# A change to a kernel

A Trainium2 kernel in raw Bass. Each change is traced through the code before it is run; then its result is given, and at the end why.

## The inputs

From the reference program:

~~~python
kernel_name = 'mk_adj_resnorm_d1_adj_r2_1de125'
_drawn_inputs = setup_inputs
def setup_inputs(seed: int=0):
    np.random.seed(seed)
    _w = jnp.asarray
    def _rec_inputs():
        import jax
        import jax.numpy as jnp
        _gk = jax.random.key(seed)
        x = -0.0005207 + 1.001 * jax.random.normal(jax.random.fold_in(_gk, 1), (2048, 256), jnp.float32)
        _a = jax.random.bernoulli(jax.random.fold_in(_gk, 2), 0.0078125, (2048, 2048))
        adj = _a.astype(jnp.int32)
        return (x, adj)
    x, adj = _rec_inputs()
    def _L0_gnn_setup():
        import jax, jax.numpy as jnp
        import numpy as np
        N = 2048
        STATE_DIM = 256
        OUTPUT_DIM = 256
        N_STEPS = 5
        W_STD = 0.02
        def _lin_params(key, out_dim, in_dim):
            W = jax.random.normal(key, (out_dim, in_dim), dtype=jnp.float32) * W_STD
            b = jnp.zeros((out_dim,), dtype=jnp.float32)
            return (W, b)
        key = jax.random.key(seed)
        ks = jax.random.split(key, 10)
        prop_state = jax.random.normal(ks[0], (N, STATE_DIM), dtype=jnp.float32)
        A = jax.random.randint(ks[1], (N, N), 0, 2, dtype=jnp.int64)
        in_W, in_b = _lin_params(ks[2], STATE_DIM, STATE_DIM)
        out_W, out_b = _lin_params(ks[3], STATE_DIM, STATE_DIM)
        r_W, r_b = _lin_params(ks[4], STATE_DIM, 3 * STATE_DIM)
        z_W, z_b = _lin_params(ks[5], STATE_DIM, 3 * STATE_DIM)
        h_W, h_b = _lin_params(ks[6], STATE_DIM, 3 * STATE_DIM)
        o1_W, o1_b = _lin_params(ks[7], STATE_DIM, STATE_DIM)
        o2_W, o2_b = _lin_params(ks[8], OUTPUT_DIM, STATE_DIM)
        return {'prop_state': prop_state, 'A': A, 'in_W': in_W, 'in_b': in_b, 'out_W': out_W, 'out_b': out_b, 'r_W': r_W, 'r_b': r_b, 'z_W': z_W, 'z_b': z_b, 'h_W': h_W, 'h_b': h_b, 'o1_W': o1_W, 'o1_b': o1_b, 'o2_W': o2_W, 'o2_b': o2_b}
    _L0_gnn_all = _L0_gnn_setup()
    _L0_gnn_in = {k: v for k, v in _L0_gnn_all.items() if k in ('in_W', 'in_b', 'out_W', 'out_b', 'r_W', 'r_b', 'z_W', 'z_b', 'h_W', 'h_b', 'o1_W', 'o1_b', 'o2_W', 'o2_b')}
    del _L0_gnn_all
    return {'x': x, 'adj': adj, 'L0_gnn_in_W': _L0_gnn_in['in_W'], 'L0_gnn_in_b': _L0_gnn_in['in_b'], 'L0_gnn_out_W': _L0_gnn_in['out_W'], 'L0_gnn_out_b': _L0_gnn_in['out_b'], 'L0_gnn_r_W': _L0_gnn_in['r_W'], 'L0_gnn_r_b': _L0_gnn_in['r_b'], 'L0_gnn_z_W': _L0_gnn_in['z_W'], 'L0_gnn_z_b': _L0_gnn_in['z_b'], 'L0_gnn_h_W': _L0_gnn_in['h_W'], 'L0_gnn_h_b': _L0_gnn_in['h_b'], 'L0_gnn_o1_W': _L0_gnn_in['o1_W'], 'L0_gnn_o1_b': _L0_gnn_in['o1_b'], 'L0_gnn_o2_W': _L0_gnn_in['o2_W'], 'L0_gnn_o2_b': _L0_gnn_in['o2_b']}
def setup_inputs(seed=0):
    import zlib
    import numpy as np
    out = dict(_drawn_inputs(seed))
    spreads = {'L0_gnn_in_b': (0.0, 0.1),
     'L0_gnn_out_b': (0.0, 0.1),
     'L0_gnn_r_b': (0.0, 0.8),
     'L0_gnn_z_b': (0.0, 0.8),
     'L0_gnn_h_b': (0.0, 0.797),
     'L0_gnn_o1_b': (0.0, 0.1),
     'L0_gnn_o2_b': (0.0, 0.1)}
    factors = {'L0_gnn_r_W': 8.0}
    for name, (base, spread) in spreads.items():
        noise = np.random.default_rng([zlib.crc32(name.encode()), seed]).standard_normal(out[name].shape)
        drawn = base * np.exp(spread * noise) if base else spread * noise
        out[name] = jnp.asarray(drawn.astype(out[name].dtype))
    for name, factor in factors.items():
        out[name] = (out[name] * factor).astype(out[name].dtype)
    return out
~~~

## The kernel

This version passes the check below. Parts that the changes do not touch are left out, as marked.

~~~python
import concourse.bass as bass
from concourse import mybir
from contextlib import ExitStack
F32 = mybir.dt.float32
F16 = mybir.dt.float16
F8 = mybir.dt.float8e4
I32 = mybir.dt.int32
U32 = mybir.dt.uint32
ACT = mybir.ActivationFunctionType
ALU = mybir.AluOpType
AX = mybir.AxisListType.X
RMAX = bass.bass_isa.ReduceOp.max
RADD = bass.bass_isa.ReduceOp.add
P = 128
N = 2048
D = 256
STEPS = 5
FT = D // P
JT = N // P
CW = 512
CH = N // CW
JC = CW // P
KT = 3 * FT
GD = 3 * D
GT = GD // P
# ... lines 26 to 28 left out
LAST = STEPS - 1
TOP = 2.0 ** 14
# ... lines 31 to 33 left out
LN_EPS = 1e-5
NEWTON = 3
PASSES = ((0, 0), (0, 1), (1, 0))
# ... lines 37 to 40 left out
Y_PLACE = {"y11": Y11, "y21": Y21, "y22": Y22, "t1": YT1, "t2": YT2, "t3": YT3, "t4": YT4}
PAIR_TILES = ((0, 0), (0, 1), (1, 1), (1, 0))
PAIR_ORDER = ((0, 1, 2, 3), (1, 2, 0, 3), (1, 2, 0, 3))
RS_ORDER = ("y11", "y22", "t12", "t3", "y21", "t4")
TURN_ORDER = {False: (0, 1, 2, 3), True: (0, 1, 3, 2)}
TJOBS = [(d, m) for d in range(2) for m in range(PAIRS)]
RING_A = 11
# ... lines 48 to 53 stand in the diff
    with ctx:
        def sb(name, shape, dt):
            return ctx.enter_context(nc.sbuf_tensor(name, shape, dt))
        def sem(name):
            return ctx.enter_context(nc.semaphore(name))
        def need(eng, s, value):
            if value > 0:
                eng.wait_ge(s, value)
# ... lines 62 to 86 left out
        state_t = sb("state_t", [P, FT, N], F32)
        sop_words = sb("sop_words", [P, NX * CW], F32)
        sop = sop_words[:, :].bitcast(F16).rearrange("p (o s n) -> p o s n", o=NX, s=2)
        split = sop_words[:, 0:4 * CW].bitcast(F16).rearrange("p (c s f n) -> p c s f n", c=2, s=2, f=FT)
        wss = sb("wss", [P, 4, 2, GD // 2], F16)
        w16 = sb("w16", [P, KT, 2, GD], F16)
        o16 = sb("o16", [P, FT, 2, 2 * D], F16)
# ... lines 94 to 98 left out
        hid = pq_words[:, 0:FT * CW].rearrange("p (k n) -> p k n", k=FT)
        hid16 = pq_words[:, FT * CW:slot_words].bitcast(F16).rearrange("p (k s n) -> p k s n", k=FT, s=2)
# ... lines 101 to 119 left out
        r_buf = tmp[:, 0:2 * CW].rearrange("p (f n) -> p f n", f=FT)
        z_buf = tmp[:, 2 * CW:4 * CW].rearrange("p (f n) -> p f n", f=FT)
        h_buf = tmp[:, 4 * CW:6 * CW].rearrange("p (f n) -> p f n", f=FT)
        rs16 = tmp[:, 6 * CW:8 * CW].bitcast(F16).rearrange("p (s f n) -> p s f n", s=2, f=FT)
# ... lines 124 to 136 left out
        bias_sb = sb("bias_sb", [P, 12], F32)
# ... lines 138 to 144 left out
        ln_mv = sb("ln_mv", [P, 2 * JC, 2], F32)
        ln_t = sb("ln_t", [P, 6, 2 * JC], F32)
        PX, SIG, PW, OMG, OMGP, UG, UO1, UO2, OM1, OM2, T0, T1, SIGX = [scal[:, i:i + 1] for i in range(13)]
        bank = [ctx.enter_context(nc.psum_tensor(f"bank{i}", [P, CW], F32)) for i in range(8)]
        bank_a, bank_b, bank_c, bank_e, bank_f = bank[0], bank[1], bank[2], bank[3], bank[7]
        gate_bank = bank[4:7]
# ... lines 151 to 186 left out
        s_c0, s_c1 = sem("s_c0"), sem("s_c1")
        s_act = sem("s_act")
        s_rs, s_rt, s_rsh, s_rsl = sem("s_rs"), sem("s_rt"), sem("s_rsh"), sem("s_rsl")
        s_keep, s_zh, s_new = sem("s_keep"), sem("s_zh"), sem("s_new")
        s_sph, s_spl = sem("s_sph"), sem("s_spl")
        s_ts, s_soph, s_sopl = sem("s_ts"), sem("s_soph"), sem("s_sopl")
        s_sfull, s_ssum, s_ssh, s_ssl = [sem(n) for n in ("s_sfull", "s_ssum", "s_ssh", "s_ssl")]
        s_turn = [[sem(f"s_turn{i}{b}") for b in range(2)] for i in range(3)]
        s_xs, s_xc, s_x22, s_xh, s_xl = sem("s_xs"), sem("s_xc"), sem("s_x22"), sem("s_xh"), sem("s_xl")
        s_o1, s_hid, s_hh, s_hl = sem("s_o1"), sem("s_hid"), sem("s_hh"), sem("s_hl")
# ... lines 197 to 202 stand in the diff
        def cols(c):
# ... lines 204 to 209 stand in the diff
            return g < 2 or t < LAST
        def y_order(t, g):
            if g == 0:
                return "y11", "y22", "t1", "t3", "t2", "y21", "t4"
# ... lines 214 to 231 left out
        def rs_before(n):
            t, c = n // CH, n % CH
            if t == 0:
                return FT * n
            pairs = 2 * (t - 1) + (1 if c >= 2 else 0)
            return FT * CH + len(RS_ORDER) * pairs + (FT * (c - 2) if t == LAST and c > 2 else 0)
# ... lines 238 to 247 left out
        def operand_block(xo, part, mm):
# ... lines 249 to 252 left out
            return 10 + 10 * part + 2 * (xo - XS1) + mm
        turn_blocks = (slice(0, 8), slice(8, 18), slice(18, 28))
# ... lines 255 to 262 left out
        def wait_turned(eng, f, n):
            for part in ((1, 2) if f else (0,)):
                for b in range(2):
                    need(eng, s_turn[part][b], 16 * turns(n, b))
        def p0_bank(c, f):
# ... lines 268 to 276 stand in the diff
        def final_split_at(c):
            return CH + (0, 1, 4)[c]
        def turned(t, c):
            return {1: (c - 1, 0), 2: (c - 1, 1)} if t == 0 and c > 0 else {}
# ... lines 281 to 285 left out
        def store_rows(sp, c):
            for h in range(2):
                if c < 2 or (c == CH - 1 and h == 0):
                    sp.wait_ge(s_norm, JC * min(c, 2) + 2 * h + 2)
                else:
                    sp.wait_ge(s_norm_a, 2 * h + 2 if c == 2 else JC + 2)
# ... lines 292 to 295 left out
        def _(sp):
# ... lines 297 to 303 left out
            sp.dma_start(bias_sb[:, :], bias).then_inc(s_bias, 16)
# ... lines 305 to 316 left out
            for k in range(2 * JT):
# ... lines 318 to 323 left out
                if k in (11, 15, 19, 23):
                    f, part = (k - 11) // 8, (k - 11) // 4 % 2
                    ns = slice(part * N // 2, (part + 1) * N // 2)
                    sp.dma_start(state_t[:, f, ns], x_t[f * P:(f + 1) * P, ns]).then_inc(s_xt[f], 16)
# ... lines 328 to 391 left out
            for t in range(1, STEPS):
# ... lines 393 to 395 left out
                for at in range(4 * (t - 1) + 1, 4 * t + 1):
                    if at == 4 * LAST - 1:
                        sp.wait_ge(s_gate, GT * (CH * LAST + 2))
# ... lines 399 to 413 left out
        def _(pool):
# ... lines 415 to 441 left out
            pool.wait_ge(s_b2, 16)
            for c in range(CH):
                pool.wait_ge(s_xr[c % 2], 16 * (c // 2 + 1))
# ... lines 445 to 450 stand in the diff
                for k in range(FT):
                    act.wait_ge(s_fold, 3 * d + k + 1)
                    nc.scalar.copy(fold[:, FT * d + k, 0:CW], bank[FT * d + k][:, :])
                act.wait_ge(s_fold, 3 * d + 3)
                nc.scalar.copy(fold[:, FT * d:FT * d + FT, CW:GD],
                               bank[4 + d][:, :].rearrange("p (k m) -> p k m", k=FT)).then_inc(s_fev, 1)
            def cast_first_row():
                half_n = N // 2
                act.wait_ge(s_row0, 16)
                nc.scalar.activation(a8[:, 0, 0:half_n], stage[:, 0, 0:half_n], ACT.Copy,
                                     accum_out=mx[:, 5:6], saturate=False).then_inc(s_cast0, 1)
                act.wait_ge(s_adj[0], 16)
                nc.scalar.activation(a8[:, 0, half_n:], stage[:, 0, half_n:], ACT.Copy,
# ... lines 464 to 483 left out
            def split_hi(c, at, new, scale=SIGX):
# ... lines 485 to 490 left out
                if at == split_at(LAST, 2):
                    act.wait_ge(s_o1, FT)
                if at == split_at(LAST, 3):
                    act.wait_ge(s_o1, 2 * FT)
                nc.scalar.activation(split[:, c % 2, 0, :, :], state_t[:, :, cols(c)], ACT.Identity, scale=scale) \
                    .then_inc(s_sph, 1)
            def state_hi(t, p):
                act.wait_ge(s_new, FT * (CH * (t - 1) + 2 * p + 2))
                act.wait_ge(s_gate, GT * pair_at(t, p))
# ... lines 500 to 503 left out
                nc.scalar.activation(sop[:, YT1:, 0, :], state_sums_at, ACT.Identity, scale=SIGX).then_inc(s_soph, 1)
# ... lines 505 to 507 left out
            def rows_hi(n, f):
# ... lines 509 to 512 left out
                if f == 0:
                    act.wait_ge(s_new, state_done(at, 0))
# ... lines 515 to 519 left out
                    nc.scalar.activation(turn[:, 0:4 * P], new[:, 0, :], ACT.Identity, scale=SIGX).then_inc(s_xh, 1)
# ... lines 521 to 523 left out
            def rows_hi_x22(n):
                c = turn_chunk(n)
                act.wait_ge(s_new, state_done(n - n % CH + c, 1))
                nc.scalar.activation(turn_slots[turn_slot(n)][:, 8 * P:10 * P].rearrange("p (m n) -> p m n", m=2),
                                     state_t[:, 1, cols(c)].rearrange("p (m e n) -> p e m n", m=2, e=2)[:, 1],
                                     ACT.Identity, scale=SIGX).then_inc(s_x22, 1)
            def rows_hi_sums(n):
                act.wait_ge(s_xs, n + 1)
                act.wait_ge(s_x22, n + 1)
                nc.scalar.activation(turn_slots[turn_slot(n)][:, 10 * P:18 * P], row_sum_words(n), ACT.Identity,
                                     scale=SIGX).then_inc(s_xh, 1)
            def gate_act(n, gi):
                dst = (r_buf, z_buf, h_buf)[gi // FT]
                act.wait_ge(s_gate, GT * n + gi + 1)
                if gi < 2 * FT:
                    need(act, s_new, FT * n if n > CH and n % CH == 2 else FT * n + gi % FT - 1)
                nc.scalar.activation(dst[:, gi % FT, :], gate_bank[gi % 3][:, :],
                                     ACT.Tanh if gi >= 2 * FT else ACT.Sigmoid,
                                     bias=bias_sb[:, 4 + gi:5 + gi], scale=UG).then_inc(s_act, 1)
            def reset_hi(n, f):
                act.wait_ge(s_rs, FT * n + f + 1)
                nc.scalar.activation(rs16[:, 0, f, :], r_buf[:, f, :], ACT.Identity, scale=SIGX).then_inc(s_rsh, 1)
            def seed(n, c, gi):
                need(act, s_act, GT * n if n == CH * LAST + 2 and gi < 3 else GT * n + gi - 2)
                if n == CH * LAST + 2 and gi == 0:
                    act.wait_ge(s_hid, FT + 1)
                if n == CH * LAST + 2 and gi in (1, 2):
                    act.wait_ge(s_y, JC + (4 if gi == 1 else 2))
                nc.scalar.activation(gate_bank[gi % 3][:, :], deg[:, 0, cols(c)], ACT.Identity,
                                     scale=vdeg[:, 0, gi:gi + 1]).then_inc(s_c0, 1)
# ... lines 554 to 560 stand in the diff
                    elif c < CH - 1:
                        seed(n + 1, c + 1, gi - 3)
                    if gi < FT:
                        reset_hi(n, gi)
# ... lines 565 to 568 left out
                    if t < LAST and c == CH - 1 and gi == 4:
                        rows_hi(n, 0)
                    if n == 0 and gi == 2:
                        state_weight_hi()
                    if t == 0 and gi == 3 and c + 1 < CH:
                        split_hi(c + 1, split_at(t, c + 1), 0)
                    if t > 0 and c % 2 == 0 and gi == 2:
# ... lines 576 to 589 stand in the diff
                    nc.scalar.activation(hid[:, m, :], hidden_bank(c, m)[:, :], ACT.Tanh,
                                         bias=bias_sb[:, 10 + m:11 + m], scale=UO1).then_inc(s_hid, 1)
            def copy_p1(t, g):
                act.wait_ge(s_p1, 4 * (t - 1) + g + 1)
                need(act, s_yl, y_before(t, g))
                if g == 2:
                    act.wait_ge(s_new, FT * pair_at(t, 0) + 1)
                if g == 0 and t > 1:
                    act.wait_ge(s_new, FT * pair_at(t - 1, 1) + 1)
                nc.scalar.copy(sum_1, bank_a[:, :]).then_inc(s_sum1, 1)
            def y_hi(t, g, name):
# ... lines 601 to 621 left out
                act.wait_ge(s_gate, GT * (CH * t + (0 if g < 2 else 2)))
                if paired(t, g) and g % 2 and name == y_order(t, g)[0]:
                    act.wait_ge(s_sopl, 2 * pair_index(t, g // 2) + 2)
                nc.scalar.activation(y_dst(t, g, name)[:, 0, :], src, ACT.Copy, scale=PSC).then_inc(s_yh, 1)
# ... lines 626 to 628 left out
            def group(t, g):
# ... lines 630 to 651 left out
            def pair_seed(t, p, gate, s):
# ... lines 653 to 663 left out
                row, scale = pair_term(p, gate, s, 0)
# ... lines 665 to 675 left out
            def pair_act(t, p, gate, i):
# ... lines 677 to 684 left out
                nc.scalar.activation(h_pair[s] if gate == 2 else slot, slot, ACT.Tanh if gate == 2 else ACT.Sigmoid,
                                     bias=bias_sb[:, 4 + gi:5 + gi], scale=UG).then_inc(s_act, 1)
            def pair_reset_hi(t, p, name):
                n, sums = pair_at(t, p), 4 * pair_index(t, p)
                if name in ("y11", "y22", "y21"):
                    tile = {"y11": 0, "y22": 2, "y21": 3}[name]
                    act.wait_ge(s_rs, FT * n + tile + 1)
                    src, dst = r_pair[:, tile, :], rs_at[name][:, 0, :]
                elif name == "t12":
                    act.wait_ge(s_rt, sums + 3)
                    src, dst = rs_sums_12, rs_t12[:, :, 0, :]
                elif name == "t3":
                    act.wait_ge(s_rt, sums + 2)
                    src, dst = sum_v, rs_t3[:, 0, :]
                else:
                    act.wait_ge(s_rt, sums + 4)
                    src, dst = r_pair[:, 1, :], rs_at["t4"][:, 0, :]
# ... lines 702 to 741 left out
            for k in range(JT + 1, 2 * JT):
                cast_rows(k)
                if JT + 3 <= k < JT + 3 + CH:
                    c = k - JT - 3
                    act.wait_ge(s_dg, c + 1)
                    nc.scalar.copy(deg[:, 0, cols(c)], bank[p0_bank(1, 1)][:, :]).then_inc(s_deg_in, 1)
# ... lines 748 to 753 left out
            def degrees_even(c):
                act.wait_ge(s_dg, CH + c + 1)
                nc.scalar.copy(deg[:, 1, cols(c)], bank[4 + c][:, :]).then_inc(s_deg_even, 1)
# ... lines 757 to 771 left out
            for t in range(1, STEPS):
# ... lines 773 to 780 left out
                if t < LAST:
# ... lines 782 to 785 left out
                    group(t, 2)
                    state_hi(t, 1)
                    group(t, 3)
                    pair_gates(t, 1)
                else:
                    split_hi(0, final_split_at(0), CH * t + 2, SIG)
                    split_hi(1, final_split_at(1), CH * t + 2, SIG)
                    group(t, 2)
                    split_hi(2, split_at(t, 2), CH * t)
# ... lines 795 to 810 stand in the diff
            def link(ins):
                chain[0] += 1
                ins.then_inc(s_sc, 1)
                dve.wait_ge(s_sc, chain[0])
            for i, (lo, hi) in enumerate(X_PARTS):
                dve.wait_ge(s_x[i], 16)
                last = nc.vector.tensor_reduce(mx[:, 7 + i:8 + i], x_nat[:, lo:hi, :],
                                               mybir.AxisListType.XY, ALU.max, apply_absolute_value=True)
            link(last)
# ... lines 820 to 822 left out
            link(nc.vector.tensor_scalar(PX.bitcast(U32), T0.bitcast(U32), EXP_BITS, None, ALU.bitwise_and))
# ... lines 824 to 834 left out
            for d in range(2):
# ... lines 836 to 840 left out
                nc.vector.scalar_tensor_tensor(v_part[:, d, :], gw[:, FT * d + 1, :],
                                               bias_sb[:, FT * d + 1:FT * d + 2], v_part[:, d, :],
                                               ALU.mult, ALU.add).then_inc(s_vpart, 1)
# ... lines 844 to 856 left out
            def split_raw(done, dst, src, scale):
                nc.vector.tensor_scalar(dst[0], src, scale, None, ALU.mult).then_inc(s_wh, 1)
                dve.wait_ge(s_wh, done)
                nc.vector.scalar_tensor_tensor(dst[1], src, scale, dst[0], ALU.mult, ALU.subtract).then_inc(s_wl, 1)
# ... lines 861 to 894 left out
            def make_diag(d):
# ... lines 896 to 898 left out
                for j in range(JT):
                    last = nc.vector.tensor_scalar(diag[d][:, j, :], ident[:, :], degc[:, d, j:j + 1], None, ALU.mult)
# ... lines 901 to 905 left out
            for d in range(2):
                for m in range(GT):
                    part = v_part[:, d, feat(m)]
                    last = nc.vector.scalar_tensor_tensor(part, v_sum[:, d, feat(m)], 1.0, ident[:, :],
# ... lines 910 to 1010 left out
            def update(n, c, f):
                k = FT * n + f + 1
                dve.wait_ge(s_act, GT * n + 4 + f + 1)
                nc.vector.tensor_tensor(z_buf[:, f, :], z_buf[:, f, :], h_buf[:, f, :], ALU.mult).then_inc(s_zh, 1)
                dve.wait_ge(s_zh, k)
                dve.wait_ge(s_keep, k)
                nc.vector.tensor_tensor(state_t[:, f, cols(c)], z_buf[:, f, :], r_buf[:, f, :], ALU.subtract) \
                    .then_inc(s_new, 1)
            def gates(t, c):
# ... lines 1020 to 1056 left out
                if ahead:
                    degree_part(n + 1, (c + 1) % CH, 0)
                if t == 0 and c + 1 < CH:
                    split_lo(c + 1, split_at(t, c + 1))
# ... lines 1061 to 1071 stand in the diff
                    degree_part(n + 1, (c + 1) % CH, 1)
                if t == 0:
# ... lines 1074 to 1096 stand in the diff
                    dve.wait_ge(s_hid, k)
                    nc.vector.tensor_scalar(hid16[:, m, 0, :], hid[:, m, :], TOP, None, ALU.mult).then_inc(s_hh, 1)
                    dve.wait_ge(s_hh, k)
                    nc.vector.scalar_tensor_tensor(hid16[:, m, 1, :], hid[:, m, :], TOP, hid16[:, m, 0, :],
                                                   ALU.mult, ALU.subtract).then_inc(s_hl, 1)
            ln_chain = [0]
            def ln_link(ins):
                ln_chain[0] += 1
                ins.then_inc(s_ln, 1)
                dve.wait_ge(s_ln, ln_chain[0])
            def statistics(c, j):
                dve.wait_ge(s_y, JC * c + j + 1)
                return nc.vector.bn_stats(ln_st[:, (JC if c == CH - 1 else 0) + j, :], y[:, c % 2, j, :])
            def residual_rows(c, js):
                dve.wait_ge(s_xb, c + 1)
                for i, j in enumerate(js):
                    if c == CH - 1 or j % 2 == 0:
                        dve.wait_ge(s_o2, 2 * c + 1 + (j if c == CH - 1 else j // 2))
# ... lines 1115 to 1122 left out
            def add_rows(c, js):
                dve.wait_ge(s_xb, c + 1)
                for j in js:
                    dve.wait_ge(s_o2, 2 * c + 1 + (j if c == CH - 1 else j // 2))
                    rows = y[:, c % 2, j, :]
                    nc.vector.scalar_tensor_tensor(rows, head_rows(c, j), UO2, rows, ALU.mult, ALU.add) \
                        .then_inc(s_y, 1)
            def aggregate(js):
                for j in js:
                    last = nc.vector.bn_aggr(ln_mv[:, j, :], ln_st[:, j, :])
                ln_link(last)
            def inverse_root(n):
                var, a, b, r = [ln_t[:, i, 0:n] for i in range(4)]
                ln_link(nc.vector.tensor_scalar(var, ln_mv[:, 0:n, 1], LN_EPS, None, ALU.add))
                ln_link(nc.vector.tensor_scalar(a.bitcast(U32), var.bitcast(U32), 1, None, ALU.logical_shift_right))
                ln_link(nc.vector.tensor_scalar(r.bitcast(I32), a.bitcast(I32), -1.0, float(0x5F3759DF),
                                                ALU.mult, ALU.add))
                for _ in range(NEWTON):
                    ln_link(nc.vector.tensor_tensor(a, r, r, ALU.mult))
                    ln_link(nc.vector.scalar_tensor_tensor(b, a, -0.5, var, ALU.mult, ALU.mult))
                    ln_link(nc.vector.scalar_tensor_tensor(r, b, 1.5, r, ALU.add, ALU.mult))
            def variance(part):
                js = slice(part * JC, (part + 1) * JC)
                nc.vector.tensor_scalar(ln_t[:, 0, js], ln_mv[:, js, 1], LN_EPS, None, ALU.add).then_inc(s_var, 1)
            def inverse_root_by_act(part):
# ... lines 1148 to 1154 stand in the diff
                ln_link(nc.vector.scalar_tensor_tensor(r, b, 1.5, r, ALU.add, ALU.mult))
                nc.vector.scalar_tensor_tensor(mr, ln_mv[:, js, 0], -1.0, r, ALU.mult, ALU.mult).then_inc(s_rstd, 1)
            def normalize(c, at, js):
                for j in js:
                    nc.vector.tensor_scalar(y[:, c % 2, j, :], y[:, c % 2, j, :], ln_mv[:, at + j, 0:1],
                                            ln_t[:, 3, at + j:at + j + 1], ALU.subtract, ALU.mult).then_inc(s_norm, 1)
            def layer_norm(c):
                aggregate(range(JC))
                inverse_root(JC)
                normalize(c, 0, range(JC))
            def sums_u(t, g):
# ... lines 1166 to 1169 left out
                if g == 2:
                    dve.wait_ge(s_new, FT * pair_at(t, 0) + 4)
                if g == 0 and t > 1:
                    dve.wait_ge(s_new, FT * pair_at(t - 1, 1) + 4)
                nc.vector.tensor_tensor(sum_u, bank_b[:, :], sum_1, ALU.add).then_inc(s_sumu, 1)
            def sums_v(t, g):
# ... lines 1176 to 1178 left out
                nc.vector.tensor_tensor(sum_v, bank_e[:, :], sum_u, ALU.add).then_inc(s_u4, 1)
            def y_sum(t, g, name):
                at = 4 * (t - 1) + g
                if name == "y22":
                    dve.wait_ge(s_p7, at + 1)
                    dve.wait_ge(s_u4, at + 1)
                    nc.vector.tensor_tensor(sum_1, bank_f[:, :], sum_v, ALU.add).then_inc(s_y22, 1)
                elif name == "y12":
                    dve.wait_ge(s_p3, at + 1)
                    dve.wait_ge(s_y22, at + 1)
                    nc.vector.tensor_tensor(sum_v, bank_c[:, :], sum_v, ALU.add).then_inc(s_y12, 1)
                elif name == "y21":
                    dve.wait_ge(s_p4, at + 1)
                    dve.wait_ge(s_u4, at + 1)
                    nc.vector.tensor_tensor(sum_u, bank_f[:, :], sum_u, ALU.add).then_inc(s_y21, 1)
# ... lines 1194 to 1296 left out
            def group(t, g):
# ... lines 1298 to 1354 left out
            def pair_degree(t, p, gate, s):
                slot = pair_banks[gate][s][:, :]
                row, scale = pair_term(p, gate, s, 1)
# ... lines 1358 to 1484 left out
            for t in range(1, STEPS):
# ... lines 1486 to 1496 left out
                if t < LAST:
# ... lines 1498 to 1502 left out
                    group(t, 2)
                    state_sums(t, 1)
                    state_lo(t, 1)
                    group(t, 3)
                    pair_gates(t, 1)
                else:
                    split_lo(0, final_split_at(0), SIG)
                    split_lo(1, final_split_at(1), SIG)
                    group(t, 2)
                    split_lo(2, split_at(t, 2))
                    layer_norm(0)
                    group(t, 3)
# ... lines 1515 to 1529 stand in the diff
            ln_link(last)
            aggregate(range(JC, 2 * JC))
            variance(1)
            inverse_root_by_act(1)
            normalize(CH - 1, JC, range(JC // 2))
        @block.tensor
        def _(pe):
            for d in range(2):
                wide = [(bank[FT * d + k][:, :], k, 0, CW) for k in range(FT)]
                narrow = [(bank[4 + d][:, k * D:(k + 1) * D], k, CW, GD) for k in range(FT)]
                order = [(p, ct) for ct in range(FT) for p in wide] + [(p, ct) for p in narrow for ct in range(FT)]
                for (dst, k, lo, hi), ct in order:
                    pe.wait_ge(s_gwp[FT * d + ct], 32)
                    last = nc.tensor.matmul(dst, iow[:, FT * d + ct, feat(k)], gw[:, FT * d + ct, lo:hi],
                                            start=ct == 0, stop=ct == FT - 1)
                    if ct == FT - 1 and (lo == 0 or k == FT - 1):
                        last.then_inc(s_fold, 1)
# ... lines 1547 to 1565 left out
            for c in range(CH):
                for f in range(FT):
                    for j in range(JQ, JT):
                        for part in range(2):
                            last = adj_mm(bank[2 * c + f], a8, j, part, f, c)
                    last.then_inc(s_q0, 1)
# ... lines 1572 to 1600 left out
            for c in range(CH):
                for f in range(FT):
                    for j in range(JQ, JT):
                        for part in range(2):
                            last = adj_mm(bank[p0_bank(c, f)], at8, j, part, f, c)
# ... lines 1606 to 1612 left out
            def product(dst, at, xo, mo, pairs, first=True, final=True):
                pe.wait_ge(s_place[mo], 16 * (at + 1))
                for m in pairs:
                    for part in range(2):
                        last = nc.tensor.matmul(dst[:, :], xop[:, m // 2, operand_block(xo, part, m % 2), :],
# ... lines 1618 to 1620 left out
                                                skip_group_check=True)
                return last
            every = range(PAIRS)
            def group(t, g):
# ... lines 1625 to 1707 left out
            def gate_tile(t, c, gi):
                n = CH * t + c
                dst = gate_bank[gi % 3]
# ... lines 1711 to 1714 left out
                for i, k in enumerate(order):
# ... lines 1716 to 1721 left out
                    for wp, xp in PASSES:
# ... lines 1723 to 1728 left out
                        last = nc.tensor.matmul(dst[:, :], w16[:, k, wp, feat(gi)], rhs, start=False,
                                                stop=i == KT - 1 and (wp, xp) == PASSES[-1],
                                                skip_group_check=True)
                last.then_inc(s_gate, 1)
            def pair_product(t, p, gate, dst, name, weights, final=False):
# ... lines 1734 to 1741 left out
                for d in range(2):
# ... lines 1743 to 1746 left out
                    for wp, xp in PASSES:
                        last = nc.tensor.matmul(dst[:, :], weights(d, wp), yop[:, d, Y_PLACE[name], xp, :],
                                                start=False,
                                                stop=final and gate < 2 and d == 1 and (wp, xp) == PASSES[-1],
                                                skip_group_check=True)
                if gate == 2:
                    half_name = "t12" if name in ("t1", "t2") else name
                    pe.wait_ge(s_rsl, rs_before(pair_at(t, p)) + RS_ORDER.index(half_name) + 1)
                    for wp, xp in PASSES:
                        last = nc.tensor.matmul(dst[:, :], weights(2, wp), rs_at[name][:, xp, :], start=False,
                                                stop=final and (wp, xp) == PASSES[-1], skip_group_check=True)
                return last
            def pair_gate(t, p, gate):
# ... lines 1760 to 1765 left out
                if (t, p, gate) == (1, 0, 0):
                    pe.wait_ge(s_c1, seeds + 4)
# ... lines 1768 to 1771 left out
                else:
                    pe.wait_ge(s_c1, seeds + 1)
                    pair_product(t, p, gate, slots[0], "y11", block(0, 0)).then_inc(s_gp1, 1)
                    pe.wait_ge(s_c1, seeds + 2)
                    pair_product(t, p, gate, slots[1], "t2", block_sum(2)).then_inc(s_gp6, 1)
                    pe.wait_ge(s_c1, seeds + 3)
                    pair_product(t, p, gate, slots[2], "t1", block_sum(1)).then_inc(s_gp5, 1)
                    pe.wait_ge(s_c1, seeds + 4)
                    pair_product(t, p, gate, slots[3], "t3", block_sum(3)).then_inc(s_gp7, 1)
                for s in PAIR_ORDER[gate]:
# ... lines 1782 to 1784 left out
                    elif s == 1:
                        pe.wait_ge(s_g12, unit + 1)
                        pair_product(t, p, gate, slots[1], "y22", block_sum(4), final=True).then_inc(s_gate, 2)
                    elif s == 3:
                        pe.wait_ge(s_g21, unit + 1)
                        pair_product(t, p, gate, slots[3], "t4", block(1, 1), final=True).then_inc(s_gate, 1)
# ... lines 1791 to 1801 stand in the diff
                                                    split[:, c % 2, xp, k, :],
                                                    start=k == 0 and (wp, xp) == PASSES[0],
                                                    stop=k == FT - 1 and (wp, xp) == PASSES[-1],
                                                    skip_group_check=True)
# ... lines 1806 to 1836 stand in the diff
                gates(0, c)
            for t in range(1, STEPS):
                first_group(t)
                group(t, 1)
                for gate in range(3):
                    pair_gate(t, 0, gate)
                group(t, 2)
                group(t, 3)
                if t < LAST:
                    for gate in range(3):
                        pair_gate(t, 1, gate)
# ... lines 1848 to 1855 stand in the diff
    import concourse.bacc as bacc
    from concourse.bass_utils import run_bass_kernel_spmd
    x, adj = np.asarray(x), np.asarray(adj)
    gates = [np.asarray(w) for w in (L0_gnn_r_W, L0_gnn_z_W, L0_gnn_h_W)]
    biases = (L0_gnn_in_b, L0_gnn_out_b, L0_gnn_r_b, L0_gnn_z_b, L0_gnn_h_b, L0_gnn_o1_b)
    arrays = {
# ... lines 1862 to 1868 left out
        "bias": np.concatenate([np.asarray(b).reshape(FT, P).T for b in biases], axis=1),
# ... lines 1870 to 1879 left out
~~~

## The check

Each version is built for the chip and then run in the instruction-level simulator with its race detector on. The run must end, and the outputs must be finite and agree with the reference within bounds. A version can fail by a data race, a semaphore race, a deadlock, NaN or inf, wrong values, a read of memory that it has not written, or a refusal by the build. The simulator fills memory that was never written with NaN and refuses most reads of bytes that still belong to an earlier tile.

## Change 1, to the kernel above

~~~diff
--- before.py
+++ after.py
@@ -48,6 +48,8 @@
 GATE_JOBS = len(TJOBS) - RING_A
 X_PARTS = ((0, 4), (4, 8), (8, 12), (12, 14), (14, 16))
 HI_PARTS = ((0, 1), (1, 4), (4, 8), (8, 12), (12, 16))
+HW = CW // 2
+QUARTERS = [(h, f) for h in range(2) for f in range(FT)]
 DEG_ROWS = 7
 def gnn_program(nc, x, x_t, adj, adj_t, io_w, gate_w, o_w, bias, o2_b, out):
     ctx = ExitStack()
@@ -197,6 +199,8 @@
         s_o2, s_y, s_ln, s_norm = sem("s_o2"), sem("s_y"), sem("s_ln"), sem("s_norm")
         s_var, s_root, s_rstd, s_norm_a = sem("s_var"), sem("s_root"), sem("s_rstd"), sem("s_norm_a")
         s_finh, s_finl = sem("s_finh"), sem("s_finl")
+        s_qgate, s_qact, s_qzh, s_qnew = sem("s_qgate"), sem("s_qact"), sem("s_qzh"), sem("s_qnew")
+        s_qhh, s_pool = sem("s_qhh"), sem("s_pool")
         s_xr = [sem("s_xr0"), sem("s_xr1")]
         s_xb = sem("s_xb")
         s_out = [sem("s_out0"), sem("s_out1")]
@@ -204,6 +208,10 @@
             return slice(c * CW, (c + 1) * CW)
         def feat(f):
             return slice(f * P, (f + 1) * P)
+        def part_of(h):
+            return slice(h * HW, (h + 1) * HW)
+        def last_cols(h):
+            return slice((CH - 1) * CW + h * HW, (CH - 1) * CW + (h + 1) * HW)
         def pq_rows(t, c, k):
             return pq[:, c, k, :, :] if t == 0 else pq_late[:, c - 2, k, :, :]
         def paired(t, g):
@@ -268,9 +276,11 @@
             return (2 * FT + 2 * c + f) % 8
         def hidden_bank(c, m):
             return bank[m] if c == 2 else bank[4 + m]
+        def last_hidden_bank(h, m):
+            return bank[((4, 7), (2, 3))[h][m]]
         def head_rows(c, j):
             if c == CH - 1:
-                return bank[(0, 1, 6, 7)[j]][:, 0:D]
+                return bank[(0, 1, 5, 6)[j]][:, 0:D]
             return bank[2 + j // 2 if c == 2 else 6 - j // 2][:, (j % 2) * D:(j % 2 + 1) * D]
         def split_at(t, c):
             return c if t == 0 else CH + c
@@ -445,6 +455,21 @@
                 for j in range(JC):
                     last = nc.gpsimd.tensor_tensor(y[:, c % 2, j, :], y[:, c % 2, j, :], b2_all, ALU.add)
                 last.then_inc(s_xb, 1)
+            var, a, b, r, mr = [ln_t[:, i, 0:JC] for i in range(5)]
+            pool.wait_ge(s_var, 1)
+            for i in range(NEWTON):
+                need(pool, s_pool, 4 * i)
+                nc.gpsimd.tensor_tensor(a, r, r, ALU.mult).then_inc(s_pool, 1)
+                pool.wait_ge(s_pool, 4 * i + 1)
+                nc.gpsimd.tensor_tensor(b, a, var, ALU.mult).then_inc(s_pool, 1)
+                pool.wait_ge(s_pool, 4 * i + 2)
+                nc.gpsimd.tensor_scalar(a, b, -0.5, 1.5, ALU.mult, ALU.add).then_inc(s_pool, 1)
+                pool.wait_ge(s_pool, 4 * i + 3)
+                nc.gpsimd.tensor_tensor(r, a, r, ALU.mult).then_inc(s_pool, 1)
+            pool.wait_ge(s_pool, 4 * NEWTON)
+            nc.gpsimd.tensor_tensor(b, ln_mv[:, 0:JC, 0], r, ALU.mult).then_inc(s_pool, 1)
+            pool.wait_ge(s_pool, 4 * NEWTON + 1)
+            nc.gpsimd.tensor_scalar(mr, b, -1.0, None, ALU.mult).then_inc(s_rstd, 1)
         @block.scalar
         def _(act):
             def fold_out(d):
@@ -554,7 +579,7 @@
             def gates(t, c):
                 n = CH * t + c
                 moves = turned(t, c)
-                for gi in range(GT):
+                for gi in range(2 * FT if n == CH * STEPS - 1 else GT):
                     gate_act(n, gi)
                     if gi < 3:
                         seed(n, c, gi + 3)
@@ -576,14 +601,31 @@
                         split_hi(c + 1, split_at(t, c + 1), CH * t)
                     if t == LAST and c == CH - 1 and gi == 0:
                         split_hi(2, final_split_at(2), n, SIG)
-                    if t == LAST and c == CH - 1 and gi == 3:
+                    if t == LAST and c == CH - 1 and gi == 2:
                         head_act(2)
-                    if t == LAST and c == CH - 1 and gi >= 4:
-                        last_split_hi(gi - 4)
-            def last_split_hi(f):
-                act.wait_ge(s_new, FT * (CH * STEPS - 1) + f + 1)
-                nc.scalar.activation(split[:, 1, 0, f, :], state_t[:, f, cols(CH - 1)], ACT.Identity, scale=SIG) \
-                    .then_inc(s_finh, 1)
+            def last_act(i):
+                h, f = QUARTERS[i]
+                gi = 2 * FT + f
+                act.wait_ge(s_qgate, i + 1)
+                nc.scalar.activation(h_buf[:, f, part_of(h)], gate_bank[gi % 3][:, part_of(h)], ACT.Tanh,
+                                     bias=bias_sb[:, 4 + gi:5 + gi], scale=UG).then_inc(s_qact, 1)
+            def last_split_hi(i):
+                h, f = QUARTERS[i]
+                act.wait_ge(s_qnew, i + 1)
+                nc.scalar.activation(split[:, 1, 0, f, part_of(h)], state_t[:, f, last_cols(h)], ACT.Identity,
+                                     scale=SIG).then_inc(s_finh, 1)
+            def last_hidden(i):
+                h, m = QUARTERS[i]
+                act.wait_ge(s_o1, FT * (CH - 1) + i + 1)
+                nc.scalar.activation(hid[:, m, part_of(h)], last_hidden_bank(h, m)[:, part_of(h)], ACT.Tanh,
+                                     bias=bias_sb[:, 10 + m:11 + m], scale=UO1).then_inc(s_hid, 1)
+                act.wait_ge(s_hid, FT * (CH - 1) + i + 1)
+                nc.scalar.activation(hid16[:, m, 0, part_of(h)], hid[:, m, part_of(h)], ACT.Copy, scale=TOP) \
+                    .then_inc(s_qhh, 1)
+            def normalize_act(c, j):
+                at = j if c == CH - 2 else JC + j
+                nc.scalar.activation(y[:, c % 2, j, :], y[:, c % 2, j, :], ACT.Identity, scale=ln_t[:, 3, at:at + 1],
+                                     bias=ln_t[:, 4, at:at + 1]).then_inc(s_norm_a, 1)
             def head_act(c):
                 for m in range(FT):
                     act.wait_ge(s_o1, FT * c + m + 1)
@@ -795,16 +837,26 @@
                     group(t, 3)
                     gates(t, 2)
                     gates(t, 3)
-            head_act(CH - 1)
-            for part, c, js in ((0, CH - 2, range(JC)), (1, CH - 1, range(JC // 2, JC))):
-                act.wait_ge(s_var, part + 1)
-                nc.scalar.activation(ln_t[:, 5, part * JC:(part + 1) * JC], ln_t[:, 0, part * JC:(part + 1) * JC],
-                                     ACT.Sqrt).then_inc(s_root, 1)
-                act.wait_ge(s_rstd, part + 1)
-                for j in js:
-                    at = part * JC + j
-                    nc.scalar.activation(y[:, c % 2, j, :], y[:, c % 2, j, :], ACT.Identity, scale=ln_t[:, 3, at:at + 1],
-                                         bias=ln_t[:, 4, at:at + 1]).then_inc(s_norm_a, 1)
+            last_act(0)
+            last_split_hi(0)
+            last_act(1)
+            last_split_hi(1)
+            last_act(2)
+            last_split_hi(2)
+            last_act(3)
+            last_hidden(0)
+            last_split_hi(3)
+            last_hidden(1)
+            last_hidden(2)
+            last_hidden(3)
+            act.wait_ge(s_rstd, 1)
+            for j in range(JC):
+                normalize_act(CH - 2, j)
+            act.wait_ge(s_var, 2)
+            nc.scalar.activation(ln_t[:, 5, JC:], ln_t[:, 0, JC:], ACT.Sqrt).then_inc(s_root, 1)
+            act.wait_ge(s_rstd, 2)
+            for j in range(JC // 2, JC):
+                normalize_act(CH - 1, j)
         @block.vector
         def _(dve):
             chain = [0]
@@ -1061,11 +1113,14 @@
                 between(3)
                 if t == 0:
                     late_sum(n, 2)
+                if t == LAST and c == CH - 1:
+                    head_split(2)
                 keep_part(n, c, 1)
+                if t == LAST and c == CH - 1:
+                    last_updates()
+                    return
                 if t == 0:
                     late_sum(n, 3)
-                if t == LAST and c == CH - 1:
-                    head_split(2)
                 update(n, c, 0)
                 between(4)
                 if ahead:
@@ -1074,23 +1129,59 @@
                     late_sum(n, 4)
                 if c == CH - 1 and t < LAST:
                     rows_lo(n, 0)
-                if t == LAST and c == CH - 1:
-                    last_split_lo(0)
                 update(n, c, 1)
-                if t == LAST and c == CH - 1:
-                    add_rows(2, range(JC // 2))
-                    last_split_lo(1)
-                    add_rows(2, range(JC // 2, JC))
                 if c == CH - 1 and t < LAST:
                     row_sums(n)
                     rows_lo(n, 1)
                 if ahead:
                     degree_part(n + 1, (c + 1) % CH, 2)
                 between(5)
-            def last_split_lo(f):
-                dve.wait_ge(s_finh, f + 1)
-                nc.vector.scalar_tensor_tensor(split[:, 1, 1, f, :], state_t[:, f, cols(CH - 1)], SIG,
-                                               split[:, 1, 0, f, :], ALU.mult, ALU.subtract).then_inc(s_finl, 1)
+            def last_update(i):
+                h, f = QUARTERS[i]
+                z, r = z_buf[:, f, part_of(h)], r_buf[:, f, part_of(h)]
+                dve.wait_ge(s_qact, i + 1)
+                nc.vector.tensor_tensor(z, z, h_buf[:, f, part_of(h)], ALU.mult).then_inc(s_qzh, 1)
+                dve.wait_ge(s_qzh, i + 1)
+                dve.wait_ge(s_keep, FT * (CH * STEPS - 1) + f + 1)
+                nc.vector.tensor_tensor(state_t[:, f, last_cols(h)], z, r, ALU.subtract).then_inc(s_qnew, 1)
+            def last_split_lo(i):
+                h, f = QUARTERS[i]
+                dve.wait_ge(s_finh, i + 1)
+                nc.vector.scalar_tensor_tensor(split[:, 1, 1, f, part_of(h)], state_t[:, f, last_cols(h)], SIG,
+                                               split[:, 1, 0, f, part_of(h)], ALU.mult, ALU.subtract) \
+                    .then_inc(s_finl, 1)
+            def last_hidden_lo(i):
+                h, m = QUARTERS[i]
+                dve.wait_ge(s_qhh, i + 1)
+                nc.vector.scalar_tensor_tensor(hid16[:, m, 1, part_of(h)], hid[:, m, part_of(h)], TOP,
+                                               hid16[:, m, 0, part_of(h)], ALU.mult, ALU.subtract).then_inc(s_hl, 1)
+            def first_root():
+                var, a, r = [ln_t[:, i, 0:JC] for i in (0, 1, 3)]
+                ln_link(nc.vector.tensor_scalar(var, ln_mv[:, 0:JC, 1], LN_EPS, None, ALU.add))
+                ln_link(nc.vector.tensor_scalar(a.bitcast(U32), var.bitcast(U32), 1, None, ALU.logical_shift_right))
+                nc.vector.tensor_scalar(r.bitcast(I32), a.bitcast(I32), -1.0, float(0x5F3759DF), ALU.mult, ALU.add) \
+                    .then_inc(s_var, 1)
+            def last_updates():
+                add_rows(2, range(JC // 2))
+                statistics(2, 0)
+                statistics(2, 1)
+                add_rows(2, range(JC // 2, JC))
+                statistics(2, 2)
+                stats = statistics(2, 3)
+                last_update(0)
+                ln_link(stats)
+                aggregate(range(JC))
+                last_split_lo(0)
+                first_root()
+                last_update(1)
+                last_split_lo(1)
+                last_update(2)
+                last_split_lo(2)
+                last_update(3)
+                last_hidden_lo(0)
+                last_split_lo(3)
+                for i in range(1, 4):
+                    last_hidden_lo(i)
             def head_split(c):
                 for m in range(FT):
                     k = FT * c + m + 1
@@ -1148,7 +1239,7 @@
                 js = slice(part * JC, (part + 1) * JC)
                 var, a, b, r, mr, root = [ln_t[:, i, js] for i in range(6)]
                 dve.wait_ge(s_var, part + 1)
-                dve.wait_ge(s_root, part + 1)
+                dve.wait_ge(s_root, part)
                 ln_link(nc.vector.reciprocal(r, root))
                 ln_link(nc.vector.tensor_tensor(a, r, r, ALU.mult))
                 ln_link(nc.vector.scalar_tensor_tensor(b, a, -0.5, var, ALU.mult, ALU.mult))
@@ -1515,15 +1606,7 @@
                     layer_norm(1)
                     gates(t, 2)
                     gates(t, 3)
-            statistics(2, 0)
-            statistics(2, 1)
-            head_split(CH - 1)
-            statistics(2, 2)
-            ln_link(statistics(2, 3))
-            aggregate(range(JC))
-            variance(0)
             add_rows(CH - 1, range(JC // 2))
-            inverse_root_by_act(0)
             add_rows(CH - 1, range(JC // 2, JC))
             for j in range(JC):
                 last = statistics(CH - 1, j)
@@ -1791,11 +1874,8 @@
             def head_hidden(c):
                 if c == 1:
                     pe.wait_ge(s_y, JC)
-                if c < CH - 1:
-                    pe.wait_ge(s_spl, final_split_at(c) + 1)
+                pe.wait_ge(s_spl, final_split_at(c) + 1)
                 for k in range(FT):
-                    if c == CH - 1:
-                        pe.wait_ge(s_finl, k + 1)
                     for m in range(FT):
                         for wp, xp in PASSES:
                             last = nc.tensor.matmul(hidden_bank(c, m)[:, :], o16[:, k, wp, feat(m)],
@@ -1806,31 +1886,70 @@
                         if k == FT - 1:
                             last.then_inc(s_o1, 1)
             def head_out(c):
-                if c == CH - 1:
-                    pe.wait_ge(s_act, GT * CH * STEPS)
-                elif 0 < c:
+                if 0 < c:
                     pe.wait_ge(s_y, JC * c)
-                groups = [[(j, k)] for j in range(JC) for k in range(FT)] if c < CH - 1 else \
-                    [[(j, k) for j in range(JC)] for k in range(FT)]
-                for group in groups:
-                    for j, k in group:
+                for j in range(JC):
+                    for k in range(FT):
                         if j == 0:
                             pe.wait_ge(s_hl, FT * c + k + 1)
                         for wp, xp in PASSES:
                             last = nc.tensor.matmul(head_rows(c, j), hid16[:, k, xp, j * P:(j + 1) * P],
                                                     o16[:, k, wp, D:2 * D],
-                                                    start=k == 0 and (wp, xp) == PASSES[0]
-                                                    and (c == CH - 1 or j % 2 == 0),
+                                                    start=k == 0 and (wp, xp) == PASSES[0] and j % 2 == 0,
                                                     stop=k == FT - 1 and (wp, xp) == PASSES[-1],
                                                     skip_group_check=True)
-                        if k == FT - 1 and (c == CH - 1 or j % 2):
+                    if j % 2:
+                        last.then_inc(s_o2, 1)
+            def last_gate(i):
+                n, (h, f) = CH * STEPS - 1, QUARTERS[i]
+                gi = 2 * FT + f
+                dst = gate_bank[gi % 3][:, part_of(h)]
+                pe.wait_ge(s_c1, GT * n + gi + 1)
+                if h > 0:
+                    pe.wait_ge(s_qact, f + 1)
+                for k in (2, 3, 0, 1, 4, 5):
+                    if k >= 2 * FT:
+                        pe.wait_ge(s_rsl, rs_before(n) + k - 2 * FT + 1)
+                    for wp, xp in PASSES:
+                        rhs = pq_rows(LAST, CH - 1, k)[:, xp, part_of(h)] if k < 2 * FT else \
+                            rs16[:, xp, k - 2 * FT, part_of(h)]
+                        last = nc.tensor.matmul(dst, w16[:, k, wp, feat(gi)], rhs, start=False,
+                                                stop=k == KT - 1 and (wp, xp) == PASSES[-1], skip_group_check=True)
+                last.then_inc(s_qgate, 1)
+            def last_hidden(h):
+                for k in range(FT):
+                    pe.wait_ge(s_finl, FT * h + k + 1)
+                    for m in range(FT):
+                        for wp, xp in PASSES:
+                            last = nc.tensor.matmul(last_hidden_bank(h, m)[:, part_of(h)], o16[:, k, wp, feat(m)],
+                                                    split[:, 1, xp, k, part_of(h)],
+                                                    start=k == 0 and (wp, xp) == PASSES[0],
+                                                    stop=k == FT - 1 and (wp, xp) == PASSES[-1],
+                                                    skip_group_check=True)
+                        if k == FT - 1:
+                            last.then_inc(s_o1, 1)
+            def last_out(h):
+                if h == 1:
+                    pe.wait_ge(s_qact, len(QUARTERS))
+                for k in range(FT):
+                    pe.wait_ge(s_hl, FT * (CH - 1 + h) + k + 1)
+                    for j in range(h * JC // 2, (h + 1) * JC // 2):
+                        for wp, xp in PASSES:
+                            last = nc.tensor.matmul(head_rows(CH - 1, j), hid16[:, k, xp, j * P:(j + 1) * P],
+                                                    o16[:, k, wp, D:2 * D],
+                                                    start=k == 0 and (wp, xp) == PASSES[0],
+                                                    stop=k == FT - 1 and (wp, xp) == PASSES[-1],
+                                                    skip_group_check=True)
+                        if k == FT - 1:
                             last.then_inc(s_o2, 1)
             def gates(t, c):
                 for gi in range(GT):
+                    if t == LAST and c == CH - 1 and gi >= 2 * FT:
+                        break
                     gate_tile(t, c, gi)
+                    if t == LAST and c == CH - 1 and gi == 2:
+                        head_hidden(2)
                     if t == LAST and c == CH - 1 and gi == 3:
-                        head_hidden(2)
-                    if t == LAST and c == CH - 1 and gi == 5:
                         head_out(2)
             pe.wait_ge(s_wl, 4)
             for c in range(CH):
@@ -1848,8 +1967,12 @@
                 else:
                     gates(t, 2)
                     gates(t, 3)
-            head_hidden(CH - 1)
-            head_out(CH - 1)
+            for i in range(len(QUARTERS)):
+                last_gate(i)
+            for h in range(2):
+                last_hidden(h)
+            for h in range(2):
+                last_out(h)
 def kernel(x, adj, L0_gnn_in_W, L0_gnn_in_b, L0_gnn_out_W, L0_gnn_out_b, L0_gnn_r_W, L0_gnn_r_b, L0_gnn_z_W,
            L0_gnn_z_b, L0_gnn_h_W, L0_gnn_h_b, L0_gnn_o1_W, L0_gnn_o1_b, L0_gnn_o2_W, L0_gnn_o2_b):
     import numpy as np
~~~

### Trace

1. The diff, hunk by hunk.
 - Constants: HW=256, QUARTERS=[(0,0),(0,1),(1,0),(1,1)] as (half, feature).
 - Six new semaphores: s_qgate, s_qact, s_qzh, s_qnew, s_qhh, s_pool.
 - Slices part_of and last_cols. last_hidden_bank gives banks 4,7 for half 0 and 2,3 for half 1. head_rows(3,j) moves to banks 0,1,5,6.
 - Pool: Newton steps on ln_t[:,0:5,0:4], and s_rstd.
 - ACT: gates(4,3) stops at gi=3, head_act(2) moves to gi=2, quarter helpers and a new tail are added.
 - DVE: head_split(2) moves ahead of keep_part(19,3,1), and last_updates replaces the rest. The s_root wait becomes `part`, and the old tail is trimmed.
 - PE: head_hidden(2) moves after gi=2 and head_out(2) after gi=3; last_gate, last_hidden and last_out are new.

2. PE `last_gate`, n=19. i=0 writes bank 5 columns 0:256, i=1 bank 6 columns 0:256, i=2 bank 5 columns 256:512, i=3 bank 6 columns 256:512. Can i=2 write bank 5 while ACT reads it? `if h > 0: pe.wait_ge(s_qact, f + 1)` gives 1 for i=2 and 2 for i=3, exactly the reads last_act(0) and last_act(1). Seeds: `pe.wait_ge(s_c1, GT * n + gi + 1)` is 119 and 120. ACT still issues seeds 4 and 5 at gi=1 and 2. The DVE degree parts of the current chunk are in left-out lines; the printed statements past the new `return` hold only the `ahead` parts, t==0 and t<LAST work, and `between(4)`, `between(5)`, whose body is left out.
 - rs_before(19)=8+42+2=52, so the waits are s_rsl 53 and 54, one per feature.

3. Accumulation bits. The Trainium skill's PSUM page says a start clears the whole bank's bits. last_gate uses start=False everywhere, so half 1 does not disturb half 0. The starts in banks 5 and 6 come only in last_out(1), behind `pe.wait_ge(s_qact, len(QUARTERS))`. Each output in last_hidden and last_out has a bank to itself, so no start clears another open group.

4. Earlier head of chunk 2. PE runs gi 0,1,2, then head_hidden(2), waiting s_spl >= 4+4+1=9. Could the DVE split_lo for it need gate 3? Its place is left out. The old DVE order ran head_split(2) directly after keep_part(1), so the split came earlier than that, and the printed code between `between(3)` and keep_part(1) contains no split. ACT head_act(2) at gi=2 waits s_o1 5 and 6. DVE head_split(2) waits s_hid 5 and 6. head_out(2) waits s_hl 5 and 6, with s_y 8 from chunk 1. gate_act(19,3) follows head_act(2), and keep_part(1) follows head_split(2). The printed order has no cycle.

5. Bank reuse.
 - Bank 4: last_hidden(0) writes it after s_finl 1. Before it on DVE comes keep_part(19,3,1), which consumes gate 3's sigmoid; its wait is in a left-out line. The path also passes ACT's in-order queue, where gate_act(19,3) precedes last_split_hi(0).
 - Bank 7: its last printed use is the group sums, whose results feed gates already computed.
 - Banks 2,3: last_hidden(1) needs s_finl 3. DVE executed `statistics(2, 3)` first, which waits s_y 12, so all reads by add_rows(2) are complete.
 - Banks 0,1: last_out(0) comes after head_out(2), whose s_hl 6 implies s_hid 6, so ACT has finished reading them.

6. Counts. s_o1 is 6 after chunk 2; last_hidden adds two per half, giving 7..10, and ACT waits 6+i+1 = 7..10. s_hid has the same values. s_qhh runs 1..4 and s_hl 7..10; last_out waits 2(3+h)+k+1 = 7,8 then 9,10. s_o2 is 6, then 7..10; add_rows(3) waits 7+j. s_act ends at 118 instead of 120, s_gate likewise, and s_new at 38. The old waits for more (head_out's 120, gate_act's 119 and 120 for s_gate, last_split_hi's 39 and 40, update's 119 and 120) are removed. All printed numbers meet.

7. Quarter chain. DVE order: update0, split0, update1, split1, update2, split2, update3, hidden_lo0, split3, hidden_lo1..3. ACT order: act0, hi0, act1, hi1, act2, hi2, act3, hidden0, hi3, hidden1..3. hidden0 needs s_o1 7, which needs s_finl 1 and 2, posted before DVE reaches hidden_lo0. PE's final s_finl 4 needs split3, behind hidden_lo0, whose s_qhh 1 does not depend on split3. It advances at each step. `dve.wait_ge(s_keep, 38+f+1)` asks for 39 or 40, both issued before last_updates.

8. SBUF reuse.
 - split[:,1]: the gate tiles of chunk 3 may read its state. The first overwrite follows s_qnew 1, from s_qact 1, from s_qgate 1, which PE posts after gate_tile(3). The skill's TensorE page states that matmuls complete in program order, so those reads are over.
 - hid and hid16: ACT overwrites them after s_o1 7. PE has by then completed head_out(2) and waited s_hl 6, so head_split(2)'s reads are complete too. ACT's read of hid after its own write is guarded by `act.wait_ge(s_hid, ...)`.
 - The halves agree: j=0,1 read hid16 columns 0:256 and j=2,3 read 256:512.

9. Pool arithmetic. first_root links var and a, and the write of r posts s_var 1. Pool posts 1: a=r*r, 2: b=a*var, 3: a=1.5-0.5b, 4: r=a*r. The second trip waits 4; the last ends at 12. Then b=mean*r is 13 and mr=-b posts s_rstd. Does Pool read its own writes too early? Each dependent instruction waits the preceding s_pool value. Every operand is SBUF fp32, as the skill's GPSIMD page requires by denying it PSUM. b is written before its first read. DVE meanwhile uses indices 4:8 of ln_t and ln_mv only, so no bytes are shared.
 - Pool comes here after `s_xb` for chunk 3, which needs the SP load of those rows. SP's order is left out; nothing printed places that load after the chunk 2 store.

10. s_rstd has two incrementing engines. Can DVE's increment meet ACT's wait for 1? DVE's comes after `dve.wait_ge(s_root, part)` = 1, posted by an ACT Sqrt issued after ACT's wait for 1 and after s_var 2. The increments are ordered. s_root is now raised once and awaited at 1.

11. `ln_link(stats)` attaches its increment after last_update(0) is emitted. The instruction object carries no other increment, and s_ln remains a DVE-only sequence. aggregate follows the wait, so ln_st is complete. s_norm reaches 10 and s_norm_a 4 then 6, matching store_rows' 10, 2, 4 and 6.

12. Weighing: the riskiest new access is last_gate(2) writing bank 5 beside ACT's half read, closed by `pe.wait_ge(s_qact, f + 1)`. Next is s_rstd with two raisers, closed by the s_root wait. No fault follows from the printed lines. What remains open is left-out placement, namely DVE's `between` body, keep_part's wait and SP's load order. The forecast is a pass.

Verdict before the run: it passes the check (chance of passing: 82 in 100).

### Result

The version passed the check. It also gave the right result on a Trainium2 chip.

## Why change 1 passed

A near version failed with a data race:

~~~text
PsumBankConflict: PSUM bank conflict (core 0): Activation READ(bank5) and the earlier PE WRITE(bank5) both use PSUM bank 5, partitions 0-31, and nothing orders them: the earlier instruction is PE instruction #4409 and engine Activation is only synchronized with PE instructions through #4389.
Prior Instruction I-10054 :  PE Matmult out=[dt.float32@bank5_set+256:[[512, 128], [1, 256]]] in=[dt.float16@areg_set+23296:[[32768, 128], [1, 256]], dt.float16@w16_set+3584:[[9216, 128], [1, 128]]] start_tensor_calc=False stop_tensor_calc=False tile_size=(128, 128) tile_position=(0, 0) 
[cut]
~~~

From that version to this one:

~~~diff
--- before.py
+++ after.py
@@ -276,7 +276,7 @@
             return (2 * FT + 2 * c + f) % 8
         def hidden_bank(c, m):
-            if c == CH - 1:
-                return bank[(4, 7)[m]]
             return bank[m] if c == 2 else bank[4 + m]
+        def last_hidden_bank(h, m):
+            return bank[((4, 7), (2, 3))[h][m]]
         def head_rows(c, j):
             if c == CH - 1:
@@ -618,5 +618,5 @@
                 h, m = QUARTERS[i]
                 act.wait_ge(s_o1, FT * (CH - 1) + i + 1)
-                nc.scalar.activation(hid[:, m, part_of(h)], hidden_bank(CH - 1, m)[:, part_of(h)], ACT.Tanh,
+                nc.scalar.activation(hid[:, m, part_of(h)], last_hidden_bank(h, m)[:, part_of(h)], ACT.Tanh,
                                      bias=bias_sb[:, 10 + m:11 + m], scale=UO1).then_inc(s_hid, 1)
                 act.wait_ge(s_hid, FT * (CH - 1) + i + 1)
@@ -1906,4 +1906,6 @@
                 dst = gate_bank[gi % 3][:, part_of(h)]
                 pe.wait_ge(s_c1, GT * n + gi + 1)
+                if h > 0:
+                    pe.wait_ge(s_qact, f + 1)
                 for k in (2, 3, 0, 1, 4, 5):
                     if k >= 2 * FT:
@@ -1920,7 +1922,7 @@
                     for m in range(FT):
                         for wp, xp in PASSES:
-                            last = nc.tensor.matmul(hidden_bank(CH - 1, m)[:, part_of(h)], o16[:, k, wp, feat(m)],
+                            last = nc.tensor.matmul(last_hidden_bank(h, m)[:, part_of(h)], o16[:, k, wp, feat(m)],
                                                     split[:, 1, xp, k, part_of(h)],
-                                                    start=h == 0 and k == 0 and (wp, xp) == PASSES[0],
+                                                    start=k == 0 and (wp, xp) == PASSES[0],
                                                     stop=k == FT - 1 and (wp, xp) == PASSES[-1],
                                                     skip_group_check=True)
~~~

The easiest place to break is bank 5 (and bank 6), now used as two column halves by PE and ACT. `last_gate(0)` fills columns 0:256 of `gate_bank[1]`, and `last_act(0)` reads them. `last_gate(2)` then writes columns 256:512 of the same bank. Disjoint columns give no protection: by the Trainium skill's PSUM page, two engines on one bank and quadrant collide whatever bytes they touch.

The near version shows this. Its message names a PE write at `bank5_set+256` with weights at `w16_set+3584`. With 1536 elements per k, that is k=2, wp=0, feature offset 512, so gi=4 in half 1: the opening block of `last_gate(2)`. The ACT instruction is cut off; it is likely the tanh of `last_act(0)`. ACT was synchronized only through PE #4389, while the write is #4409.

Of the differing lines, `if h > 0: pe.wait_ge(s_qact, f + 1)` orders this pair. It asks for 1 before half 1 of bank 5 and 2 before half 1 of bank 6, the increments of `last_act(0)` and `last_act(1)`.

The other differing lines give each hidden half its own banks: 4 and 7, then 2 and 3. They would keep PE's half 1 off banks ACT is reading, but the near run stopped before testing that (not run). `last_out(1)` enters banks 5 and 6 only after `s_qact` reaches 4.

The trace in hindsight. The forecast was right. Step 2 decided it, naming the exact pair in the near version's message and the wait that closes it. One statement in step 2 is false: the printed statements past the new `return` "hold only the `ahead` parts, t==0 and t<LAST work, and `between(4)`, `between(5)`". `update(n, c, 0)` and `update(n, c, 1)` are skipped too; `last_update` replaces them, as step 6 half notes. Recounting confirms the other numbers, among them 119 and 120 for `s_c1`, 53 and 54 for `s_rsl`, and 13 for `s_pool`. Steps 2, 4, 5 and 9 leaned on left-out lines: the `between` body, the place of chunk 2's `split_lo`, the wait in `keep_part`, and SP's load order. The simulator pass settles these for the checker; the chip result shows one right run.

To carry over. When a pipeline is split into column halves that stay in one PSUM bank, check that the write of the second half waits for the other engine's read of the first, because the conflict goes by bank and quadrant, not by column.
